# A change to a kernel

A Trainium2 kernel in raw Bass. Each change is traced through the code before it is run; then its result is given, and at the end why.

## The inputs

The reference program's inputs, by name, type and shape:

~~~text
x: float32 [16, 64, 256]
ctx_2048: float32 [16, 64, 256]
mask_BxS2_bk0: bool [16, 64]
g_xattn: float32 [2]
g_ffn: float32 [2]
L0_xattn_w: float32 [256]
L0_xattn_u: float32 [256]
L0_ffn_w_gate_up: float32 [2048, 256]
L0_ffn_w_proj: float32 [256, 1024]
L1_ffn_weight: float32 [256, 256]
L1_ffn_weight_scale: float32 []
L1_ffn_bias: float32 [256]
~~~

## The kernel

This version passes the check below. Parts that the changes do not touch are left out, as marked.

~~~python
from contextlib import ExitStack
import concourse.bass as bass
from concourse import mybir
from concourse.alu_op_type import AluOpType as ALU
ACT = mybir.ActivationFunctionType
AX_X = mybir.AxisListType.X
F32 = mybir.dt.float32
BF16 = mybir.dt.bfloat16
FP16 = mybir.dt.float16
U16 = mybir.dt.uint16
U32 = mybir.dt.uint32
U8 = mybir.dt.uint8
P = 128
LN_EPS = 1e-5
RMS_EPS = 2.0 ** -23
GROUP = 64
SCALE_MIN = 1e-8
WARM_UP = 10
WARM_LAST = 6
WARM_TURN = 8
BONUS_CAP = 60.0
FP8_MAX = 448.0
# ... lines 23 to 25 left out
MASKED = 1e30
def gated_blocks(nc, x, ctx_in, mask, g_xattn, g_ffn, w_decay, u_bonus, w_gate_up, w_proj,
                 w_lin, w_lin_scale, b_lin, out):
    B, T, C = x.shape
    H = w_proj.shape[1]
    NTOK = B * T
    TILES = NTOK // P
    CHUNKS = 2
    TPC = TILES // CHUNKS
    CT = TPC * P
    BPC = B // CHUNKS
    CH = C // P
    HT = H // P
    RG = 4
    PAIRS = 6
    UNITS = 2 * TILES
    PARTS = [(0, 2), (2, 2), (4, 2), (6, 1), (7, 1)]
    LOW_DVE = 8
    TANH_FROM = 11
    SPACE = [6, 7, 4, 5, 0]
    LAST = [(0, 2), (2, 2), (4, 2), (6, 1), (7, 1)]
    LAST_BANK = [1, 2, 3, 6, 5]
    X_PARTS = [(0, 2), (2, 2), (4, 2), (6, 2)]
    XN_BANKS = [(2, 3), (6, 7)]
    GU_PAIRS = 4
    QUANT_ORDER = [0, 1, 4, 2, 3, 5]
    SCALE_ROWS = 24
    SCALE_ROW = [0, 8, 4, 12, 16, 20]
    BLOCKS = SCALE_ROWS // 2
    WARM_FRONT = 6
    WARM_ROWS = 16
    GUARD_ROWS = 65
    X_PIECES = [(0, 2), (2, 4), (4, 8)]
    WQ_GATE, WQ_UP, WQ_PROJ = [1, 4], [2, 5], [3, 6]
    assert (C, T, H, CT) == (256, 64, 1024, 512)
    with ExitStack() as ctx:
        def sb(name, shape, dt=F32):
            return ctx.enter_context(nc.sbuf_tensor(name, shape, dt))
        def sem(name):
            return ctx.enter_context(nc.semaphore(name))
        ps = ctx.enter_context(nc.psum_tensor("ps", [P, 8, 512], F32))
        xs = sb("xs", [P, TILES, C])
# ... lines 68 to 74 left out
        wabs = sb("wabs", [P, PAIRS, 1024], BF16)
        wscale = sb("wscale", [P, PAIRS, 1024], BF16)
        wmask = sb("wmask", [P, 2, 1024], BF16)
        wsign = sb("wsign", [P, 2, 1024], BF16)
        ident = sb("ident", [P, P])
        sign_bits = sb("sign_bits", [P, 1], U32)
        group_sum = sb("group_sum", [P, BLOCKS, SCALE_ROWS], BF16)
        group_spread = sb("group_spread", [SCALE_ROWS, BLOCKS, P], BF16)
        neg_bf = sb("neg_bf", [P, P], BF16)
        scales = sb("scales", [SCALE_ROWS, 512], BF16)
        scale_max = sb("scale_max", [16, 1])
        wu_row = sb("wu_row", [2, C])
        gate_row = sb("gate_row", [1, 5])
        dec_ones = sb("dec_ones", [P, BPC * (T + 1)])
        minus_half = sb("minus_half", [P, TPC])
        t_row = sb("t_row", [GUARD_ROWS, CT], BF16)
        ngrow = sb("ngrow", [1, C])
        ngres = sb("ngres", [1, C])
        ngres2 = sb("ngres2", [1, C], BF16)
# ... lines 94 to 99 left out
        tg = sb("tg", [P, 4])
# ... lines 101 to 105 left out
        stats = sb("stats", [P, TILES, 6])
        mv = sb("mv", [P, 4, TILES, 2])
# ... lines 108 to 137 left out
        E = sb("E", [P, TILES, P])
# ... lines 139 to 156 left out
        ET = wp_raw[:, 0, :]
# ... lines 158 to 162 left out
        res = xs
        in_x = [sem("in_x0"), sem("in_x1"), sem("in_x2")]
# ... lines 165 to 175 left out
        rest_ready = sem("rest_ready")
# ... lines 177 to 181 left out
        ident_ready = sem("ident_ready")
        const_ready = sem("const_ready")
        group_0 = sem("group_0")
        spread_0 = sem("spread_0")
        group_ready = sem("group_ready")
        edges_ready = sem("edges_ready")
        dec_0 = sem("dec_0")
        dec_ready = sem("dec_ready")
        cols_ready = sem("cols_ready")
        decay_exp = sem("decay_exp")
        tg_ready = sem("tg_ready")
        guard_rows = sem("guard_rows")
        GV_ready = sem("GV_ready")
        vT_ready = sem("vT_ready")
        kT_ready = sem("kT_ready")
        ctxT_ready = sem("ctxT_ready")
        G_ready = sem("G_ready")
        den_ready = sem("den_ready")
        ln_den = sem("ln_den")
        inv_ready = sem("inv_ready")
        scan_ready = sem("scan_ready")
# ... lines 203 to 207 left out
        y_ready = sem("y_ready")
        yT_ready = sem("yT_ready")
        res_ready = [sem(f"res_ready{i}") for i in range(4)]
        mv_ready = [sem(f"mv_ready{i}") for i in range(4)]
        ve_ready = sem("ve_ready")
        rstd_ready = [sem(f"rstd_ready{i}") for i in range(4)]
        xn_ready = [sem(f"xn_ready{i}") for i in range(4)]
        xn_ready_act = sem("xn_ready_act")
        own_v = sem("own_v")
# ... lines 217 to 262 left out
        wl_f = sem("wl_f")
# ... lines 264 to 282 left out
        ROW_GROUPS = [0, 2, 1, 3]
        def unit(n):
            if n < 2 * TPC:
                return n % TPC, n // TPC
            return n // 2, n % 2
        def proj_at(i):
            bank = (4, 4, 5, 5, 4, 4, 5, 0)[i]
            o = 0 if i >= 6 else (i % 2) * C
            return ps[:, bank, o:o + C]
        def xn_bank(k):
            return ps[:, XN_BANKS[k // 2][k % 2], :].rearrange("p (c t) -> p c t", c=CH)
        def part_tile(q, j):
            o = (j % 2) * C
            return ps[:, SPACE[q], o:o + C]
        def by_half(a):
            return a.rearrange("p (c t) -> p c t", c=CH)
        def last_tokens(k):
            first, n = LAST[k]
            return slice(first * P, (first + n) * P)
        def xqt_block(k):
            return xqt[:, :, last_tokens(k)]
        def xqa_block(k):
            return xqa[:, :, last_tokens(k)]
        def xq_block(k):
            return xq[:, :, last_tokens(k)]
# ... lines 308 to 329 left out
        def _(pool):
            own = [0]
            def link(ins):
                own[0] += 1
                ins.then_inc(own_p, 1)
                pool.wait_ge(own_p, own[0])
# ... lines 336 to 351 left out
            def power_and_shift(stage, first, n, count):
                tiles = slice(first, first + n)
                pool.wait_ge(mv_ready[stage], count)
                link(pool.tensor_scalar(ve[:, stage, tiles], mv[:, stage, tiles, 1], LN_EPS, 1.0, ALU.add, ALU.mult))
                pool.tensor_tensor(rstd[:, stage, tiles], ve[:, stage, tiles], minus_half[:, 0:n],
                                   ALU.pow).then_inc(rstd_ready[stage], 1)
                link(pool.tensor_scalar(nmean[:, tiles], mv[:, stage, tiles, 0], -1.0, 0.0, ALU.mult, ALU.add))
                pool.wait_ge(rstd_ready[stage], count)
                pool.tensor_tensor(shift[:, tiles], nmean[:, tiles], rstd[:, stage, tiles],
                                   ALU.mult).then_inc(shift_ready, 1)
            def power(stage, first, n, count):
                tiles = slice(first, first + n)
                pool.wait_ge(mv_ready[stage], count)
                link(pool.tensor_scalar(ve[:, stage, tiles], mv[:, stage, tiles, 1], LN_EPS, 1.0, ALU.add, ALU.mult))
                pool.tensor_tensor(rstd[:, stage, tiles], ve[:, stage, tiles], minus_half[:, 0:n],
                                   ALU.pow).then_inc(rstd_ready[stage], 1)
# ... lines 368 to 370 left out
            pool.wait_ge(tg_ready, 2)
            pool.tensor_tensor(wls_tg[:, :], wls[:, :], tg[:, 3:4], ALU.mult).then_inc(wls_ready, 1)
            def weight_part(n):
                if n == 0:
                    pool.wait_ge(wl_f, 1)
                    ins = pool.tensor_scalar(wl_parts[:, 0, :, :], wl[:, :, :], 1.0, 0.0, ALU.mult, ALU.add)
                elif n == 1:
                    ins = pool.tensor_tensor(wl_res[:, 0, :, :], wl[:, :, :], wl_parts[:, 0, :, :], ALU.subtract)
                elif n == 2:
                    ins = pool.tensor_scalar(wl_parts[:, 1, :, :], wl_res[:, 0, :, :], 1.0, 0.0, ALU.mult, ALU.add)
                else:
                    ins = pool.tensor_tensor(wl_parts[:, 2, :, :], wl_res[:, 0, :, :], wl_parts[:, 1, :, :], ALU.subtract)
                ins.then_inc(wl_ready, 1)
            def mean_square(q):
                first, n = PARTS[q]
                tiles = slice(first, first + n)
                pool.wait_ge(sq_ready, 2 * (first + n) + (2 if q == 0 else 0))
                link(pool.tensor_tensor(msum[:, tiles], ssq[:, 0, tiles], ssq[:, 1, tiles], ALU.add))
                link(pool.tensor_scalar(msq[:, tiles], msum[:, tiles], 1.0 / H, rms_eps[:, 0:1], ALU.mult, ALU.add))
                link(pool.tensor_tensor(rinv[:, tiles], msq[:, tiles], minus_half[:, 0:n], ALU.pow))
                pool.tensor_scalar(rcoef[:, tiles], rinv[:, tiles], tg[:, 2:3], 0.0, ALU.mult,
                                   ALU.add).then_inc(rms_ready, 1)
# ... lines 393 to 399 left out
            pool.wait_ge(in_bias, 16)
            pool.tensor_scalar(bias_g[:, :], bias_bc[:, :], tg[:, 3:4], 0.0, ALU.mult, ALU.add).then_inc(bias_ready, 1)
            for n in range(4):
                if n > 0:
# ... lines 404 to 416 left out
        def _(act):
            act.dma_start(wu_row[0:1, :], w_decay.rearrange("(a c) -> a c", a=1)).then_inc(in_wu, 16)
            act.dma_start(wu_row[1:2, :], u_bonus.rearrange("(a c) -> a c", a=1)).then_inc(in_wu, 16)
            act.dma_start(gate_row[:, 0:2], g_xattn.rearrange("(a c) -> a c", a=1)).then_inc(in_gates, 16)
            act.dma_start(gate_row[:, 2:4], g_ffn.rearrange("(a c) -> a c", a=1)).then_inc(in_gates, 16)
            act.dma_start(gate_row[:, 4:5], w_lin_scale.rearrange("(a c) -> a c", a=1)).then_inc(in_gates, 16)
            act.preload_act_table_set("exp_and_others")
            act.wait_ge(gates_ps, 1)
            act.activation(tg[:, :], ps[:, 6, 0:4], ACT.Tanh).then_inc(tg_ready, 1)
            act.activation(wls[:, :], ps[:, 6, 4:5], ACT.Copy, scale=-1.0).then_inc(tg_ready, 1)
            act.preload_act_table_set("natural_log_exp_and_others")
            act.wait_ge(cols_ready, 2)
            act.activation(exp_out[:, :], exp_in[:, :], ACT.Exp).then_inc(decay_exp, 1)
            act.wait_ge(dec_0, 2)
            act.wait_ge(decay_exp, 1)
            for c in range(CH):
                act.activation(dec[:, c, :], dec_ones[:, :], ACT.Copy, scale=decay[:, c:c + 1]).then_inc(dec_ready, 1)
            def front_values(h):
                for c in range(CH):
                    act.wait_ge(vT_ready, CH * h + c + 1)
                    act.activation(ctxT[:, c, h * CT:(h + 1) * CT], ps[:, 2 + c, :], ACT.Copy).then_inc(ctxT_ready, 1)
            def front_keys(h):
                if h == 0:
                    act.wait_ge(edges_ready, 1)
                for c in range(CH):
                    k = CH * h + c
                    kps = ps[:, c, :].rearrange("p (b t) -> p b t", t=T)
                    act.wait_ge(kT_ready, k + 1)
                    act.activation(kv[:, k, 0, :, 1:T + 1], kps, ACT.Exp).then_inc(G_ready, 1)
            def invert(k):
                act.wait_ge(den_ready, k + 1)
                act.activation(den[:, k, :], den[:, k, :], ACT.Ln).then_inc(ln_den, 1)
                act.wait_ge(ln_den, k + 1)
                act.activation(den[:, k, :], den[:, k, :], ACT.Exp, scale=-1.0).then_inc(inv_ready, 1)
            def ln_apply(stage, first, n, count):
                act.wait_ge(shift_ready, count)
                for i in range(first, first + n):
                    ins = act.activation(xn[:, i, :], res[:, i, :], ACT.Identity, scale=rstd[:, stage, i:i + 1],
                                         bias=shift[:, i:i + 1])
                ins.then_inc(xn_ready_act, 1)
            def weights_in(p):
                act.wait_ge(wT_ps, p + 1)
                act.activation(wT[:, p, :], ps[:, 4 + 2 * (p % 2):6 + 2 * (p % 2), :].rearrange("p a b -> p (a b)"), ACT.Copy).then_inc(wT_ready, 1)
            def rest_in(n):
                p = QUANT_ORDER[n]
                act.wait_ge(rest_ps, n + 1)
                act.activation(wscale[:, p, :].rearrange("p (a b) -> p a b", a=2), ps[:, 6:8, :],
                               ACT.Copy).then_inc(rest_ready, 1)
            def xn_high(k):
                h, o = X_PARTS[k][0] // TPC, (X_PARTS[k][0] % TPC) * P
                act.wait_ge(xnT_ps, k + 1)
                act.activation(xhi[:, h, :, o:o + 2 * P], xn_bank(k), ACT.Copy).then_inc(xhi_ready, 1)
            def xn_low(k):
                h, o = X_PARTS[k][0] // TPC, (X_PARTS[k][0] % TPC) * P
                act.wait_ge(xleft_ps, k + 1)
                act.activation(xlo[:, h, :, o:o + 2 * P], xn_bank(k), ACT.Copy).then_inc(xlo_ready, 1)
            front_values(0)
            front_keys(0)
            weights_in(0)
            weights_in(1)
            front_values(1)
            weights_in(2)
            weights_in(3)
            invert(0)
            front_keys(1)
            weights_in(4)
            weights_in(5)
            invert(1)
            rest_in(0)
            rest_in(1)
            invert(2)
            ln_apply(1, 0, TPC // 2, 1)
            xn_high(0)
            xn_high(1)
            xn_low(0)
            xn_low(1)
            invert(3)
            act.preload_act_table_set("silu_and_others")
            def silu(n):
                act.wait_ge(gate_ps, n + 1)
                if n >= 2:
                    act.wait_ge(h_ready, n - 1)
                if n < TANH_FROM:
                    act.activation(sil[:, n % 2, :], ps[:, 0, :], ACT.Silu).then_inc(sil_ready, 1)
                else:
                    act.activation(sil[:, n % 2, :], ps[:, 0, :], ACT.Tanh, scale=0.5).then_inc(th_ready, 1)
            def square(n):
                i, f = unit(n)
                act.wait_ge(h_ready, n + 1)
                act.activation(sq[:, n % 2, :], hbuf[:, n % 2, :], ACT.Square, accum_out=ssq[:, f, i:i + 1]).then_inc(sq_ready, 1)
            def h_high(n):
                act.wait_ge(hT_ps, n + 1)
                act.activation(hhi[:, n % 2, :], ps[:, 3, :], ACT.Copy).then_inc(hhi_ready, 1)
            def h_low(n):
                act.wait_ge(left_ps, n + 1)
                act.activation(hlo[:, n % 2, :], ps[:, 3, :], ACT.Copy).then_inc(hlo_ready, 1)
            def linear_weight():
                act.wait_ge(wlT_ps, 1)
                act.wait_ge(wls_ready, 1)
                act.activation(wl[:, :, :].rearrange("p c o -> p (c o)"), ps[:, 7, :], ACT.Copy,
                               scale=wls_tg[:, 0:1]).then_inc(wl_f, 1)
            def channels_in(out, q, ps_sem, done):
                first, n = PARTS[q]
                act.wait_ge(ps_sem, q + 1)
                act.activation(out[:, :, first * P:(first + n) * P],
                               ps[:, SPACE[q], 0:CH * n * P].rearrange("p (c t) -> p c t", c=CH), ACT.Copy).then_inc(done, 1)
            def softmax_exp(q):
                first, n = PARTS[q]
                act.wait_ge(scs_ready, q + 1)
                act.wait_ge(E_0, 1)
                for s in range(2):
                    r = slice(64 * s, 64 * s + 64)
                    act.activation(E[r, first:first + n, 64 * s:64 * s + 64], scs[r, first:first + n, :],
                                   ACT.Exp).then_inc(E_ready, 1)
            def attn_in(q):
                first, n = PARTS[q]
                act.wait_ge(ET_ps, q + 1)
                act.activation(ET[:, first * P:(first + n) * P], ps[:, SPACE[q], 0:n * P], ACT.Copy).then_inc(ET_ready, 1)
            for n in range(UNITS):
                if n == TANH_FROM:
# ... lines 537 to 590 left out
            def magnitude(k, scale):
                act.activation(xqa_block(k), xn3T[:, :, last_tokens(k)], ACT.Abs, scale=scale[:, 0:1]).then_inc(xqa_ready, 1)
            def scaled(k):
                act.activation(xqt_block(k), xn3T[:, :, last_tokens(k)], ACT.Copy, scale=finv[:, 0:1]).then_inc(xqv_ready, 1)
# ... lines 595 to 604 left out
        def _(pe):
            def front_values(h):
                pe.wait_ge(in_ctx[h], 16)
                for c in range(CH):
                    if h > 0:
                        pe.wait_ge(ctxT_ready, CH * (h - 1) + c + 1)
                    for i in range(TPC):
                        t = pe.transpose(ps[:, 2 + c, i * P:(i + 1) * P],
                                         ctx_sb[:, h * TPC + i, c * P:(c + 1) * P], ident[:, :])
                    t.then_inc(vT_ready, 1)
            def front_keys(h):
# ... lines 616 to 619 left out
                for c in range(CH):
# ... lines 621 to 625 left out
                    mm = pe.matmul(ps[:, c, :], ngparts[0:GUARD_ROWS, c * P:(c + 1) * P], t_row[0:GUARD_ROWS, :],
                                   start=False, stop=True, skip_group_check=True)
                    mm.then_inc(kT_ready, 1)
            def weight_transposes(p):
                if p < GU_PAIRS:
# ... lines 631 to 646 left out
            def weight_sums(p):
                if p == 0:
                    pe.wait_ge(wT_ready, PAIRS)
                    pe.wait_ge(group_ready, 2)
                pe.wait_ge(wabs_ready, p + 1)
                for a in range(2):
                    mm = pe.matmul(ps[0:SCALE_ROWS, 6, :], group_sum[:, SCALE_ROW[p] // 2 + a, :],
                                   wabs[:, p, a * 512:(a + 1) * 512], start=(p == 0 and a == 0),
                                   stop=(p == PAIRS - 1 and a == 1), skip_group_check=True)
                mm.then_inc(wsum_ps, 1)
            def weight_rest(n):
                p = QUANT_ORDER[n]
                if n == 0:
                    pe.wait_ge(wT_ready, PAIRS)
                    pe.wait_ge(spread_ready, 1)
                    pe.wait_ge(neg_ready, 2)
                else:
                    pe.wait_ge(rest_ready, n)
                pe.wait_ge(wsc_ready, 1)
                pe.wait_ge(wabs_ready, p + 1)
                for a in range(2):
                    bank = 6 + a
                    pe.matmul(ps[:, bank, :], group_spread[:, SCALE_ROW[p] // 2 + a, :], scales[:, :],
                              start=True, stop=False)
                    mm = pe.matmul(ps[:, bank, :], neg_bf[:, :], wabs[:, p, a * 512:(a + 1) * 512], start=False, stop=True)
                mm.then_inc(rest_ps, 1)
            def spread_scales():
                pe.wait_ge(scale_max_ready, 1)
                t = pe.transpose(ps[:, 4, 0:16], scale_max[:, :].broadcast_to([16, P]), ident[0:16, 0:16])
                t.then_inc(gspread_ps, 1)
            def spread_greatest():
                pe.wait_ge(xn3T_ready, 2)
                pe.wait_ge(amax_ready, 1)
                pe.transpose(ps[:, 7, 0:P], amax1[:, :].broadcast_to([P, P]), ident[:, :]).then_inc(aspread_ps, 1)
            def y_back(h):
                pe.wait_ge(y_ready, CH * (h + 1))
                if h == 0:
                    pe.wait_ge(ctxT_ready, CHUNKS * CH)
                else:
                    pe.wait_ge(rest_ready, PAIRS)
                    pe.wait_ge(wl_f, 1)
                for i in range(TPC):
                    for c in range(CH):
                        o = (i % 2) * C + c * P
                        t = pe.transpose(ps[:, XN_BANKS[h][i // 2], o:o + P], y[:, CH * h + c, i * P:(i + 1) * P], ident[:, :])
                    if i % 2:
                        t.then_inc(yT_ready, 1)
            def ffn_in(k):
                first, n = X_PARTS[k]
                bank = XN_BANKS[k // 2][k % 2]
                pe.wait_ge(res_ready[1], (1, 1, 2, 3)[k])
                if k == 0:
                    pe.wait_ge(xn_ready_act, 1)
                else:
                    pe.wait_ge(xn_ready[1], k)
                for c in range(CH):
                    for i in range(n):
                        o = (c * n + i) * P
                        t = pe.matmul(ps[:, bank, o:o + P], xn[:, first + i, c * P:(c + 1) * P], ident[:, :],
                                      start=(c == 0 and i == 0), stop=False, is_transpose=True, skip_group_check=True)
                t.then_inc(xnT_ps, 1)
            def ffn_in_left(k):
                first, n = X_PARTS[k]
                h, o = first // TPC, (first % TPC) * P
                pe.wait_ge(xhi_ready, k + 1)
                pe.matmul(xn_bank(k), neg_ident[:, :], xhi[:, h, :, o:o + n * P], start=False, stop=True,
                          skip_group_check=True).then_inc(xleft_ps, 1)
            def channel_major(stage, q, ready):
                first, n = PARTS[q]
                if stage == 2:
                    pe.wait_ge(xn_ready[2], q + 1)
                    if q < 2:
                        pe.wait_ge(xlo_ready, q + 3)
                elif q < 2:
                    pe.wait_ge(xn_ready_act, q + 2)
                else:
                    pe.wait_ge(xn_ready[3], q - 1)
                for c in range(CH):
                    for i in range(n):
                        o = (c * n + i) * P
                        t = pe.transpose(ps[:, SPACE[q], o:o + P], xn[:, first + i, c * P:(c + 1) * P], ident[:, :])
                t.then_inc(ready, 1)
            def products(n, up):
                i, f = unit(n)
                h, o = i // TPC, (i % TPC) * P
                bank = 1 + n % 2 if up else 0
                for c in range(CH):
                    w = wT[:, 2 * f + up, c * 512:(c + 1) * 512]
                    pe.matmul(ps[:, bank, :], xhi[:, h, c, o:o + P], w, start=(c == 0), stop=False)
                    mm = pe.matmul(ps[:, bank, :], xlo[:, h, c, o:o + P], w, start=False, stop=(c == CH - 1))
                return mm
            def gate(n):
                if n == 0:
                    pe.wait_ge(G_ready, CHUNKS * CH)
                    pe.wait_ge(xlo_ready, 2)
                    pe.wait_ge(wq_ready, WQ_GATE[0])
                if n == TPC:
                    pe.wait_ge(wq_ready, WQ_GATE[1])
                if n == 2 * TPC:
                    pe.wait_ge(xlo_ready, 3)
                if n == 3 * TPC:
                    pe.wait_ge(xlo_ready, 4)
                if n >= 1:
                    pe.wait_ge(sil_ready, n)
                products(n, 0).then_inc(gate_ps, 1)
            def up(n):
                if n == 0:
                    pe.wait_ge(wq_ready, WQ_UP[0])
                if n == TPC:
                    pe.wait_ge(wq_ready, WQ_UP[1])
                if n >= 2:
                    pe.wait_ge(h_ready, n - 1)
                products(n, 1).then_inc(up_ps, 1)
            def h_back(n):
                pe.wait_ge(h_ready, n + 1)
                if n >= 1:
                    pe.wait_ge(hlo_ready, n)
                for j in range(4):
                    t = pe.matmul(ps[:, 3, j * P:(j + 1) * P], hbuf[:, n % 2, j * P:(j + 1) * P], ident[:, :],
                                  start=(j == 0), stop=False, is_transpose=True, skip_group_check=True)
                t.then_inc(hT_ps, 1)
            def h_left(n):
                pe.wait_ge(hhi_ready, n + 1)
                pe.matmul(ps[:, 3, :], neg_ident[:, :], hhi[:, n % 2, :], start=False, stop=True,
                          skip_group_check=True).then_inc(left_ps, 1)
            def project(n):
                i, f = unit(n)
                if n == 0:
                    pe.wait_ge(gmax_done, 1)
                    pe.wait_ge(wT_ready, PAIRS)
                    pe.wait_ge(wq_ready, WQ_PROJ[0])
                if n == TPC:
                    pe.wait_ge(wq_ready, WQ_PROJ[1])
                if n == 8:
                    pe.wait_ge(res_ready[2], 1)
                if n == 12:
                    pe.wait_ge(res_ready[2], 2)
                if n == 14:
                    pe.wait_ge(sil_ready, UNITS)
# ... lines 786 to 792 left out
                if f == 1:
                    mm.then_inc(proj_ps, 1)
            def scores(q):
                first, n = PARTS[q]
                pe.wait_ge(qT_ready, q + 1)
                for i in range(n):
                    for s in range(2):
                        r = (first + i) * P + 64 * s
                        for c in range(CH):
                            mm = pe.matmul(ps[64 * s:64 * s + 64, SPACE[q], i * T:(i + 1) * T],
                                           qT[:, c, r:r + 64], ctxT[:, c, r:r + 64],
                                           start=(c == 0), stop=(c == CH - 1))
                mm.then_inc(sc_ps, 1)
            def probs_back(q):
                first, n = PARTS[q]
                pe.wait_ge(E_ready, 2 * (q + 1))
                pe.wait_ge(sc_read, q + 1)
                for i in range(n):
                    t = pe.transpose(ps[:, SPACE[q], i * P:(i + 1) * P], E[:, first + i, :], ident[:, :])
                t.then_inc(ET_ps, 1)
            def attend(q):
                first, n = PARTS[q]
                pe.wait_ge(ET_ready, q + 1)
                for i in range(n):
                    mm = pe.matmul(part_tile(q, i), ET[:, (first + i) * P:(first + i + 1) * P],
                                   ctx_sb[:, first + i, :], start=True, stop=True)
                mm.then_inc(att_ps, 1)
            def linear_weight():
                pe.wait_ge(in_wlin, 16)
                pe.wait_ge(rest_ready, PAIRS)
                for c in range(CH):
                    for o in range(2):
                        t = pe.transpose(ps[:, 7, c * C + o * P:c * C + (o + 1) * P],
                                         wlin_raw[:, o, c * P:(c + 1) * P], ident[:, :])
                t.then_inc(wlT_ps, 1)
            def residual_back(k):
                first, n = LAST[k]
                pe.wait_ge(res_ready[3], k + 1)
                if k == 0:
                    pe.wait_ge(bias_ready, 1)
# ... lines 833 to 842 left out
                for i in range(n):
                    pe.matmul(ps[:, LAST_BANK[k], i * C:(i + 1) * C], ident[:, :], res[:, first + i, :], start=False,
                              stop=False, skip_group_check=True)
            def keep_warm(n, bank, data):
                if bank == 7:
                    pe.wait_ge(xn3T_ready, 2)
                if bank == 4:
                    pe.wait_ge(xn3T_ready, 3)
                for _ in range(n):
                    pe.matmul(ps[:, bank, :], neg_bf[:, :], data[:, 0, 0:512], start=True, stop=True)
            pe.wait_ge(ident_ready, 1)
            for _ in range(WARM_ROWS):
                pe.transpose(ps[:, 7, 0:P], ident[:, :], ident[:, :])
# ... lines 856 to 867 left out
            pe.wait_ge(cols_ready, 2)
            pe.wait_ge(tg_ready, 2)
            weight_transposes(0)
            weight_transposes(1)
            front_values(1)
            weight_transposes(2)
            weight_transposes(3)
            front_keys(1)
            weight_transposes(4)
            weight_transposes(5)
            pe.wait_ge(neg_ready, 2)
            pe.wait_ge(wabs_ready, 1)
            pe.wait_ge(G_ready, CHUNKS * CH)
            keep_warm(WARM_FRONT, 0, wabs)
            for p in range(PAIRS):
                weight_sums(p)
            y_back(0)
            weight_rest(0)
            weight_rest(1)
            spread_scales()
            ffn_in(0)
            ffn_in(1)
            ffn_in_left(0)
            ffn_in_left(1)
            weight_rest(2)
            for n in range(UNITS + 2):
# ... lines 894 to 972 left out
        def _(dve):
            own = [0]
            def step(ins):
                own[0] += 1
                ins.then_inc(own_v, 1)
                return own[0]
            def after(count):
                dve.wait_ge(own_v, count)
            def ln_stats(stage, first, n):
                last = None
                for i in range(first, first + n):
                    if stage == 0 and (i, i + 2) in X_PIECES:
                        dve.wait_ge(in_x[i // 2], 16)
                    now = step(dve.bn_stats(stats[:, i, :], res[:, i, :]))
                    if i > first:
                        after(last)
                        step(dve.bn_aggr(mv[:, stage, i - 1, :], stats[:, i - 1, :]))
                    last = now
                after(last)
                dve.bn_aggr(mv[:, stage, first + n - 1, :], stats[:, first + n - 1, :]).then_inc(mv_ready[stage], 1)
            def ln_apply(stage, first, n, count):
                dve.wait_ge(mv_ready[stage], count)
                dve.wait_ge(rstd_ready[stage], count)
                for i in range(first, first + n):
                    ins = dve.tensor_scalar(xn[:, i, :], res[:, i, :], mv[:, stage, i, 0:1], rstd[:, stage, i:i + 1],
                                            ALU.subtract, ALU.mult)
                ins.then_inc(xn_ready[stage], 1)
            def wkv_product(k):
                h, c = k // CH, k % CH
                v = ctxT[:, c, h * CT:(h + 1) * CT].rearrange("p (b t) -> p b t", t=T)
                dve.wait_ge(ctxT_ready, k + 1)
                dve.wait_ge(G_ready, k + 1)
                dve.tensor_tensor(kv[:, k, 1, :, 1:T + 1], kv[:, k, 0, :, 1:T + 1], v, ALU.mult).then_inc(GV_ready, 1)
            def wkv_scan(k):
                c = k % CH
                if k < CH:
                    dve.wait_ge(dec_ready, c + 1)
                dve.wait_ge(GV_ready, k + 1)
                for w in range(2):
                    scan = dve.tensor_tensor_scan(sums[:, k, w, :, :].rearrange("p b t -> p (b t)"), dec[:, c, :],
                                                  kv[:, k, w, :, :].rearrange("p b t -> p (b t)"), 0.0, ALU.mult, ALU.add)
                scan.then_inc(scan_ready, 1)
            def wkv_bonus(k):
                c = k % CH
                dve.wait_ge(scan_ready, k + 1)
                for w in range(2):
                    ins = dve.scalar_tensor_tensor(out=ratio[:, w, k, :].rearrange("p (b t) -> p b t", t=T),
                                                   in0=kv[:, k, w, :, 1:T + 1], scalar=gain[:, c:c + 1],
                                                   in1=sums[:, k, w, :, 0:T], op0=ALU.mult, op1=ALU.add)
                    ins.then_inc(den_ready if w == 0 else Rv_ready, 1)
            def den_scan(k):
                dve.wait_ge(G_ready, k + 1)
                dve.tensor_tensor_scan(sums[:, k, 0, :, :].rearrange("p b t -> p (b t)"), dec[:, k % CH, :],
                                       kv[:, k, 0, :, :].rearrange("p b t -> p (b t)"), 0.0, ALU.mult,
                                       ALU.add).then_inc(den_scanned, 1)
            def den_bonus(k):
                c = k % CH
                dve.wait_ge(den_scanned, k - CH + 1)
                dve.scalar_tensor_tensor(out=den[:, k, :].rearrange("p (b t) -> p b t", t=T),
                                         in0=kv[:, k, 0, :, 1:T + 1], scalar=gain[:, c:c + 1],
                                         in1=sums[:, k, 0, :, 0:T], op0=ALU.mult, op1=ALU.add).then_inc(den_ready, 1)
            def num_scan(k):
                dve.wait_ge(GV_ready, k + 1)
                dve.tensor_tensor_scan(sums[:, k, 1, :, :].rearrange("p b t -> p (b t)"), dec[:, k % CH, :],
                                       kv[:, k, 1, :, :].rearrange("p b t -> p (b t)"), 0.0, ALU.mult,
                                       ALU.add).then_inc(scan_ready, 1)
            def num_bonus(k):
                c = k % CH
                dve.wait_ge(scan_ready, k + 1)
                dve.scalar_tensor_tensor(out=y[:, k, :].rearrange("p (b t) -> p b t", t=T),
                                         in0=kv[:, k, 1, :, 1:T + 1], scalar=gain[:, c:c + 1],
                                         in1=sums[:, k, 1, :, 0:T], op0=ALU.mult, op1=ALU.add).then_inc(Rv_ready, 1)
            def wkv(k):
                wkv_product(k)
                wkv_scan(k)
                wkv_bonus(k)
            def wkv_out(k):
                dve.wait_ge(Rv_ready, k + 1)
                dve.wait_ge(inv_ready, k + 1)
                dve.tensor_tensor(y[:, k, :], y[:, k, :], den[:, k, :], ALU.mult).then_inc(y_ready, 1)
            def residual(stage, first, n, src, coef, count):
                for i in range(n):
                    ins = dve.scalar_tensor_tensor(out=res[:, first + i, :], in0=src(i),
                                                   scalar=coef(first + i), in1=res[:, first + i, :],
                                                   op0=ALU.mult, op1=ALU.add)
                ins.then_inc(res_ready[stage], 1)
                dve.wait_ge(res_ready[stage], count)
            def mix_out():
                dve.wait_ge(tg_ready, 1)
                dve.wait_ge(yT_ready, 2)
                residual(1, 0, TPC, lambda i: ps[:, XN_BANKS[0][i // 2], (i % 2) * C:(i % 2 + 1) * C], lambda i: tg[:, 0:1], 1)
            def mix_pair(k):
                dve.wait_ge(yT_ready, k + 1)
                residual(1, 2 * k, 2, lambda i: ps[:, XN_BANKS[1][k - 2], i * C:(i + 1) * C], lambda i: tg[:, 0:1], k)
            def weights_abs(p):
                dve.wait_ge(wT_ready, p + 1)
                dve.tensor_scalar(wabs[:, p, :].bitcast(U16), wT[:, p, :].bitcast(U16), 0x7FFF, None,
                                  ALU.bitwise_and).then_inc(wabs_ready, 1)
            def weights_scale():
                dve.wait_ge(wsum_ps, PAIRS)
                dve.tensor_scalar(scales[:, :], ps[0:SCALE_ROWS, 6, :], 1.0 / GROUP, SCALE_MIN,
                                  ALU.mult, ALU.max).then_inc(wsc_ready, 1)
            def greatest_scales():
                dve.wait_ge(wsc_ready, 1)
                dve.tensor_reduce(scale_max[:, :], scales[0:16, :], AX_X, ALU.max).then_inc(scale_max_ready, 1)
            def quant_sign(p):
                n = QUANT_ORDER.index(p)
                b = n % 2
                dve.wait_ge(wmag_ready, n + 1)
                dve.scalar_tensor_tensor(out=wT[:, p, :].bitcast(U32), in0=wT[:, p, :].bitcast(U32), scalar=sign_bits[:, 0:1],
                                         in1=wmask[:, b, :].bitcast(U32), op0=ALU.bitwise_and,
                                         op1=ALU.bitwise_or).then_inc(wq_ready, 1)
            def quant_here_0(p):
                n = QUANT_ORDER.index(p)
                b = n % 2
                dve.wait_ge(rest_ready, n + 1)
                if n >= 2:
                    dve.wait_ge(wq_ready, n - 1)
                dve.tensor_tensor(wsign[:, b, :], wscale[:, p, :], wabs[:, p, :], ALU.is_lt).then_inc(own_mask, 1)
                dve.tensor_tensor(wmask[:, b, :], wabs[:, p, :], wscale[:, p, :], ALU.add).then_inc(own_mask, 1)
            def quant_here_1(p):
                n = QUANT_ORDER.index(p)
                b = n % 2
                dve.wait_ge(own_mask, 2 * n + 2)
                dve.tensor_tensor(wmask[:, b, :], wmask[:, b, :], wsign[:, b, :], ALU.mult).then_inc(wmag_ready, 1)
            def quant_here(p):
                quant_here_0(p)
                quant_here_1(p)
            def gate_product(n):
                b = n % 2
                dve.wait_ge(th_ready, n - TANH_FROM + 1)
                dve.scalar_tensor_tensor(out=sil[:, b, :], in0=sil[:, b, :], scalar=1.0, in1=ps[:, 0, :],
                                         op0=ALU.add, op1=ALU.mult).then_inc(sil_ready, 1)
            def h_low(n):
                dve.wait_ge(hhi_ready, n + 1)
                dve.tensor_tensor(hlo[:, n % 2, :], ps[:, 3, :], hhi[:, n % 2, :], ALU.subtract).then_inc(hlo_ready, 1)
# ... lines 1109 to 1121 left out
            def ffn_out(q):
                first, n = PARTS[q]
                dve.wait_ge(rms_ready, q + 1)
                dve.wait_ge(proj_ps, first + n)
                residual(2, first, n, lambda i: proj_at(first + i), lambda i: rcoef[:, i:i + 1], q + 1)
# ... lines 1127 to 1140 left out
            def masks():
                dve.wait_ge(in_mask, 32)
                dve.tensor_scalar(mask_f[:, :, :], mask_u8[:, :, :], 1.0, 0.0, ALU.mult, ALU.add).then_inc(mask_f_ready, 1)
                dve.memset(E[:, :, :], 0.0).then_inc(E_0, 1)
                dve.wait_ge(mask_f_ready, 1)
                dve.tensor_scalar(mask_add[:, :, :], mask_f[:, :, :], -1.0, MASKED, ALU.add, ALU.mult).then_inc(mask_ready, 1)
            def softmax_out(q):
                first, n = PARTS[q]
                tiles = slice(first, first + n)
                dve.wait_ge(E_ready, 2 * (q + 1))
                after(step(dve.tensor_reduce(ssum[:, tiles], E[:, tiles, :], AX_X, ALU.add)))
                after(step(dve.reciprocal(sinv[:, tiles], ssum[:, tiles])))
                after(step(dve.scalar_tensor_tensor(out=scoef[:, tiles], in0=sinv[:, tiles], scalar=tg[:, 1:2],
                                                    in1=valid[:, tiles], op0=ALU.mult, op1=ALU.mult)))
            def attn_out(q):
                first, n = PARTS[q]
                dve.wait_ge(att_ps, q + 1)
                residual(3, first, n, lambda j: part_tile(q, j), lambda i: scoef[:, i:i + 1], q + 1)
            def part_stats(stage, q):
                ln_stats(stage, *PARTS[q])
            def part_apply(stage, q):
                ln_apply(stage, *PARTS[q], q + 1)
            def greatest(q):
                first, n = PARTS[q]
                if q < 2:
                    dve.wait_ge(xn_ready_act, q + 2)
                else:
                    dve.wait_ge(xn_ready[3], q - 1)
                return step(dve.tensor_reduce(amax[:, q:q + 1], xn[:, first:first + n, :].rearrange("p i c -> p (i c)"),
                                              AX_X, ALU.max, apply_absolute_value=True))
            dve.memset(sign_bits[:, :], 0x80008000)
            dve.memset(ngparts[:, :], 0.0).then_inc(guard_rows, 1)
            dve.memset(group_sum[:, :, :], 0.0).then_inc(group_0, 1)
            dve.wait_ge(group_0, 1)
            diagonal = group_sum.rearrange("p k m -> p (k m)")
            for s in range(2):
                dve.memset(diagonal[64 * s:64 * s + 64, s:s + (BLOCKS - 1) * (SCALE_ROWS + 2) + 1:SCALE_ROWS + 2],
                           1.0).then_inc(group_ready, 1)
            dve.wait_ge(ident_ready, 1)
            dve.tensor_scalar(neg_ident[:, :], ident[:, :], -1.0, None, ALU.mult).then_inc(neg_ready, 1)
            dve.tensor_scalar(neg_bf[:, :], ident[:, :], -1.0, None, ALU.mult).then_inc(neg_ready, 1)
            def power_of_two():
                dve.wait_ge(gspread_ps, 1)
                dve.tensor_reduce(gmax_all[:, :], ps[:, 4, 0:16].rearrange("p (g n) -> p g n", g=2), AX_X,
                                  ALU.max).then_inc(gmax_done, 1)
                dve.wait_ge(gmax_done, 1)
                after(step(dve.tensor_tensor(prod[:, :], gmax_all[:, 0:1], gmax_all[:, 1:2], ALU.mult)))
                after(step(dve.tensor_scalar(pexp[:, :].bitcast(mybir.dt.uint32), prod[:, :].bitcast(mybir.dt.uint32),
                                             0x7F800000, None, ALU.bitwise_and)))
                after(step(dve.reciprocal(prod[:, :], pexp[:, :])))
                after(step(dve.tensor_scalar(pscale[:, :], prod[:, :], 0.25, None, ALU.mult)))
                dve.tensor_scalar(rms_eps[:, :], pscale[:, :], pscale[:, 0:1], RMS_EPS, ALU.mult, ALU.mult)
# ... lines 1193 to 1197 left out
            n1 = step(dve.tensor_scalar(guard[:, :], wcol, 0.0, None, ALU.max))
            dve.tensor_scalar(exp_in[:, 0:CH], wcol, 0.0, None, ALU.min).then_inc(cols_ready, 1)
            dve.tensor_scalar(ngrow[:, :], wu_row[0:1, :], -1.0, 0.0, ALU.mult, ALU.min).then_inc(guard_rows, 1)
            after(n1)
# ... lines 1202 to 1214 left out
            ln_apply(0, 0, TPC, 1)
            dve.wait_ge(in_x[2], 16)
            ln_stats(0, TPC, TPC)
            wkv(0)
            ln_apply(0, TPC, TPC, 2)
            weights_abs(0)
            wkv(1)
            weights_abs(1)
            wkv_out(0)
            for p in range(2, PAIRS):
                weights_abs(p)
            wkv_out(1)
            den_scan(2)
            weights_scale()
            mix_out()
            ln_stats(1, 0, TPC)
            den_bonus(2)
            greatest_scales()
            ln_apply(1, TPC // 2, TPC // 2, 1)
            den_scan(3)
            den_bonus(3)
            quant_here(0)
            quant_sign(0)
            quant_here(1)
            quant_sign(1)
            power_of_two()
            for n in range(UNITS):
                ffn_mul(n)
# ... lines 1243 to 1276 left out
                if n == 8:
                    part_apply(2, 0)
                    masks()
                    dve.tensor_reduce(valid[:, :], mask_f[:, :, :], AX_X, ALU.max)
                    dve.tensor_scalar(pscale_half[:, :], pscale[:, :], 0.5, None, ALU.mult).then_inc(halved, 1)
                if n == 9:
                    ffn_out(1)
# ... lines 1284 to 1352 left out
_INS = ['x', 'ctx_2048', 'mask_BxS2_bk0', 'g_xattn', 'g_ffn', 'L0_xattn_w', 'L0_xattn_u', 'L0_ffn_w_gate_up',
        'L0_ffn_w_proj', 'L1_ffn_weight', 'L1_ffn_weight_scale', 'L1_ffn_bias']
_OUTS = [((16, 64, 256), 'float32')]
def kernel(**inputs):
# ... lines 1357 to 1362 left out
    for name in _INS:
# ... lines 1364 to 1367 left out
        args.append(nc.dram_tensor(f"in_{name}_dram", a.shape, _mybir.dt.from_np(a.dtype), kind="ExternalInput").ap())
    for i, (shape, dtype) in enumerate(_OUTS):
        dt = _mybir.dt.from_np(_np.dtype(dtype))
        args.append(nc.dram_tensor(f"out_{i}_dram", shape, dt, kind="ExternalOutput").ap())
# ... lines 1372 to 1376 left out
~~~

## The check

Each version is built for the chip and then run in the instruction-level simulator with its race detector on. The run must end, and the outputs must be finite and agree with the reference within bounds. A version can fail by a data race, a semaphore race, a deadlock, NaN or inf, wrong values, a read of memory that it has not written, or a refusal by the build. The simulator fills memory that was never written with NaN and refuses most reads of bytes that still belong to an earlier tile. The race detector takes semaphore waits and drains, with what follows from them, as order. Queue order serves between TensorE's matmuls and transposes, except in the row-tile case below; on another engine it does not order a compute instruction's write after an earlier compute instruction's read, whatever the distance. It also counts as data races, when nothing orders them, two engines on one PSUM bank and 32-partition quadrant, reads included; two matmuls from different row tiles of one tiling mode into one bank and quadrant; and two Pool instructions in which different Q7 cores both read or both write the same 16 partitions, the cores being counted from each operand's start partition. A wait on an engine's compute instruction covers its earlier compute instructions. Most reads of SBUF or PSUM bytes last written under another tensor's name are refused, padding included.

## Change 1, to the kernel above

~~~diff
--- before.py
+++ after.py
@@ -81,6 +81,7 @@
         group_sum = sb("group_sum", [P, BLOCKS, SCALE_ROWS], BF16)
         group_spread = sb("group_spread", [SCALE_ROWS, BLOCKS, P], BF16)
         neg_bf = sb("neg_bf", [P, P], BF16)
+        ident_tg = sb("ident_tg", [P, P])
         scales = sb("scales", [SCALE_ROWS, 512], BF16)
         scale_max = sb("scale_max", [16, 1])
         wu_row = sb("wu_row", [2, C])
@@ -190,6 +191,9 @@
         cols_ready = sem("cols_ready")
         decay_exp = sem("decay_exp")
         tg_ready = sem("tg_ready")
+        ident_tg_ready = sem("ident_tg_ready")
+        mix_ps = sem("mix_ps")
+        mix_ready = sem("mix_ready")
         guard_rows = sem("guard_rows")
         GV_ready = sem("GV_ready")
         vT_ready = sem("vT_ready")
@@ -425,6 +429,9 @@
             act.activation(tg[:, :], ps[:, 6, 0:4], ACT.Tanh).then_inc(tg_ready, 1)
             act.activation(wls[:, :], ps[:, 6, 4:5], ACT.Copy, scale=-1.0).then_inc(tg_ready, 1)
             act.preload_act_table_set("natural_log_exp_and_others")
+            act.wait_ge(ident_ready, 1)
+            act.wait_ge(tg_ready, 1)
+            act.activation(ident_tg[:, :], ident[:, :], ACT.Copy, scale=tg[:, 0:1]).then_inc(ident_tg_ready, 1)
             act.wait_ge(cols_ready, 2)
             act.activation(exp_out[:, :], exp_in[:, :], ACT.Exp).then_inc(decay_exp, 1)
             act.wait_ge(dec_0, 2)
@@ -462,6 +469,9 @@
                 act.wait_ge(rest_ps, n + 1)
                 act.activation(wscale[:, p, :].rearrange("p (a b) -> p a b", a=2), ps[:, 6:8, :],
                                ACT.Copy).then_inc(rest_ready, 1)
+            def mix_in(b):
+                act.wait_ge(mix_ps, b + 1)
+                act.activation(res[:, 2 * b:2 * b + 2, :].rearrange("p i c -> p (i c)"), ps[:, b, :], ACT.Copy).then_inc(mix_ready, 1)
             def xn_high(k):
                 h, o = X_PARTS[k][0] // TPC, (X_PARTS[k][0] % TPC) * P
                 act.wait_ge(xnT_ps, k + 1)
@@ -482,14 +492,18 @@
             weights_in(4)
             weights_in(5)
             invert(1)
+            mix_in(0)
+            mix_in(1)
             rest_in(0)
             rest_in(1)
-            invert(2)
-            ln_apply(1, 0, TPC // 2, 1)
+            act.wait_ge(mix_ready, 2)
+            ln_apply(1, 0, 2, 1)
+            ln_apply(1, 2, 2, 1)
             xn_high(0)
             xn_high(1)
             xn_low(0)
             xn_low(1)
+            invert(2)
             invert(3)
             act.preload_act_table_set("silu_and_others")
             def silu(n):
@@ -680,25 +694,41 @@
                 pe.transpose(ps[:, 7, 0:P], amax1[:, :].broadcast_to([P, P]), ident[:, :]).then_inc(aspread_ps, 1)
             def y_back(h):
                 pe.wait_ge(y_ready, CH * (h + 1))
-                if h == 0:
-                    pe.wait_ge(ctxT_ready, CHUNKS * CH)
-                else:
-                    pe.wait_ge(rest_ready, PAIRS)
-                    pe.wait_ge(wl_f, 1)
+                pe.wait_ge(rest_ready, PAIRS)
+                pe.wait_ge(wl_f, 1)
                 for i in range(TPC):
                     for c in range(CH):
                         o = (i % 2) * C + c * P
                         t = pe.transpose(ps[:, XN_BANKS[h][i // 2], o:o + P], y[:, CH * h + c, i * P:(i + 1) * P], ident[:, :])
                     if i % 2:
                         t.then_inc(yT_ready, 1)
+            def mix_x():
+                pe.wait_ge(in_x[0], 16)
+                pe.wait_ge(in_x[1], 16)
+                pe.wait_ge(G_ready, CHUNKS * CH)
+                for i in range(TPC):
+                    o = (i % 2) * C
+                    pe.matmul(ps[:, i // 2, o:o + C], ident[:, :], xs[:, i, :], start=(i % 2 == 0), stop=False,
+                              skip_group_check=True)
+            def mix_y():
+                pe.wait_ge(y_ready, CH)
+                pe.wait_ge(ident_tg_ready, 1)
+                for i in range(TPC):
+                    for c in range(CH):
+                        o = (i % 2) * C + c * P
+                        mm = pe.matmul(ps[:, i // 2, o:o + P], y[:, c, i * P:(i + 1) * P], ident_tg[:, :], start=False,
+                                       stop=(i % 2 == 1 and c == CH - 1), skip_group_check=True)
+                    if i % 2:
+                        mm.then_inc(mix_ps, 1)
             def ffn_in(k):
                 first, n = X_PARTS[k]
                 bank = XN_BANKS[k // 2][k % 2]
-                pe.wait_ge(res_ready[1], (1, 1, 2, 3)[k])
-                if k == 0:
-                    pe.wait_ge(xn_ready_act, 1)
+                if k < 2:
+                    pe.wait_ge(ctxT_ready, CHUNKS * CH)
+                    pe.wait_ge(xn_ready_act, k + 1)
                 else:
-                    pe.wait_ge(xn_ready[1], k)
+                    pe.wait_ge(res_ready[1], k - 1)
+                    pe.wait_ge(xn_ready[1], k - 1)
                 for c in range(CH):
                     for i in range(n):
                         o = (c * n + i) * P
@@ -718,7 +748,7 @@
                     if q < 2:
                         pe.wait_ge(xlo_ready, q + 3)
                 elif q < 2:
-                    pe.wait_ge(xn_ready_act, q + 2)
+                    pe.wait_ge(xn_ready_act, q + 3)
                 else:
                     pe.wait_ge(xn_ready[3], q - 1)
                 for c in range(CH):
@@ -737,7 +767,8 @@
                 return mm
             def gate(n):
                 if n == 0:
-                    pe.wait_ge(G_ready, CHUNKS * CH)
+                    pe.wait_ge(mix_ready, 2)
+                    pe.wait_ge(mv_ready[1], 1)
                     pe.wait_ge(xlo_ready, 2)
                     pe.wait_ge(wq_ready, WQ_GATE[0])
                 if n == TPC:
@@ -878,10 +909,10 @@
             pe.wait_ge(neg_ready, 2)
             pe.wait_ge(wabs_ready, 1)
             pe.wait_ge(G_ready, CHUNKS * CH)
-            keep_warm(WARM_FRONT, 0, wabs)
+            mix_x()
             for p in range(PAIRS):
                 weight_sums(p)
-            y_back(0)
+            mix_y()
             weight_rest(0)
             weight_rest(1)
             spread_scales()
@@ -1057,13 +1088,22 @@
                                                    op0=ALU.mult, op1=ALU.add)
                 ins.then_inc(res_ready[stage], 1)
                 dve.wait_ge(res_ready[stage], count)
-            def mix_out():
-                dve.wait_ge(tg_ready, 1)
-                dve.wait_ge(yT_ready, 2)
-                residual(1, 0, TPC, lambda i: ps[:, XN_BANKS[0][i // 2], (i % 2) * C:(i % 2 + 1) * C], lambda i: tg[:, 0:1], 1)
+            def mix_stats():
+                last = None
+                for i in range(TPC):
+                    if i % 2 == 0:
+                        dve.wait_ge(mix_ps, i // 2 + 1)
+                    o = (i % 2) * C
+                    now = step(dve.bn_stats(stats[:, i, :], ps[:, i // 2, o:o + C]))
+                    if i > 0:
+                        after(last)
+                        step(dve.bn_aggr(mv[:, 1, i - 1, :], stats[:, i - 1, :]))
+                    last = now
+                after(last)
+                dve.bn_aggr(mv[:, 1, TPC - 1, :], stats[:, TPC - 1, :]).then_inc(mv_ready[1], 1)
             def mix_pair(k):
-                dve.wait_ge(yT_ready, k + 1)
-                residual(1, 2 * k, 2, lambda i: ps[:, XN_BANKS[1][k - 2], i * C:(i + 1) * C], lambda i: tg[:, 0:1], k)
+                dve.wait_ge(yT_ready, k - 1)
+                residual(1, 2 * k, 2, lambda i: ps[:, XN_BANKS[1][k - 2], i * C:(i + 1) * C], lambda i: tg[:, 0:1], k - 1)
             def weights_abs(p):
                 dve.wait_ge(wT_ready, p + 1)
                 dve.tensor_scalar(wabs[:, p, :].bitcast(U16), wT[:, p, :].bitcast(U16), 0x7FFF, None,
@@ -1163,7 +1203,7 @@
             def greatest(q):
                 first, n = PARTS[q]
                 if q < 2:
-                    dve.wait_ge(xn_ready_act, q + 2)
+                    dve.wait_ge(xn_ready_act, q + 3)
                 else:
                     dve.wait_ge(xn_ready[3], q - 1)
                 return step(dve.tensor_reduce(amax[:, q:q + 1], xn[:, first:first + n, :].rearrange("p i c -> p (i c)"),
@@ -1226,11 +1266,9 @@
             wkv_out(1)
             den_scan(2)
             weights_scale()
-            mix_out()
-            ln_stats(1, 0, TPC)
+            mix_stats()
             den_bonus(2)
             greatest_scales()
-            ln_apply(1, TPC // 2, TPC // 2, 1)
             den_scan(3)
             den_bonus(3)
             quant_here(0)
~~~

### Trace

1. The hunks in order:
   - New SBUF tensor `ident_tg` [128,128] fp32.
   - New semaphores `ident_tg_ready`, `mix_ps`, `mix_ready`.
   - ScalarE writes `ident_tg` from `ident`, scaled by `tg[:, 0:1]`.
   - New ScalarE `mix_in(b)`: PSUM bank b to `res` tiles 2b and 2b+1.
   - ScalarE order: `mix_in(0)`, `mix_in(1)` after `invert(1)`; two `ln_apply` calls cover tiles 0 to 3; `invert(2)` moves behind `xn_low(1)`.
   - `y_back` loses its h == 0 branch; `mix_x` and `mix_y` are new on TensorE, banks 0 and 1.
   - `ffn_in`, `channel_major` and `greatest` get new counts on `xn_ready_act`, `res_ready[1]`, `xn_ready[1]`.
   - `gate(0)` waits on `mix_ready` and `mv_ready[1]` in place of `G_ready`.
   - `keep_warm(WARM_FRONT, 0, wabs)` and `y_back(0)` give way to `mix_x()` and `mix_y()`.
   - VectorE: `mix_out` becomes `mix_stats`, reading banks 0 and 1; `mix_pair` counts drop; the stage 1 `ln_stats` and VectorE's `ln_apply` for tiles 2 and 3 go.

2. Who writes `ident_tg` before its read? ScalarE waits `ident_ready` 1 and `tg_ready` 1, then writes all 128×128 elements with a per-partition scale. TensorE waits `ident_tg_ready` 1 in `mix_y`. The operands are SBUF to SBUF, legal for ScalarE. `tg` is written by the Tanh whose increment is the awaited one.

3. Are the values meant by `mix_y` right? `y[:, c, i*P:(i+1)*P]` is the stationary operand, channels by tokens; `ident_tg` is channels by channels with tg on the diagonal. The Trainium skill's TensorE page gives `lhsT.T @ rhs`, so the output is tokens by channels, y times tg. For i=0, c=0 the output is bank 0 columns 0:128; for i=3, c=1 it is bank 1 columns 384:512. `mix_x` puts x into columns 0:256 and 256:512 by an identity matmul. The sum is x + tg·y, what `mix_out` computed.

4. Does the start flag spoil a half of the bank? `start=(i % 2 == 0)` clears bank 0's bits at i=0 and bank 1's at i=2. At i=1 the bits of columns 256:512 are clear, so the write overwrites. No later start falls in these banks before `mix_y`, which therefore adds. That agrees with the PSUM page's rule of a first flag only on the first matmul in the bank.

5. Are banks 0 and 1 free at `mix_x`? Their earlier users shown are `front_keys`, read by ScalarE's Exp with `G_ready`; `pe.wait_ge(G_ready, CHUNKS * CH)` is 4, all four reads. The removed `keep_warm` wrote only bank 0 and nothing read it. `xs` tiles 0 to 3 are covered by `in_x[0]` and `in_x[1]`.

6. Does the moved order deadlock? `mix_y` needs `y_ready` 2, from `wkv_out(0)` and `wkv_out(1)`, which need `inv_ready` 2 from `invert(0)`, `invert(1)`; both precede `mix_in` on ScalarE. Then `mix_ps` reaches 1 after i=1 and 2 after i=3. `rest_in(0)` needs `rest_ps`, which needs `wsc_ready` from `weights_scale`, ahead of `mix_stats` on VectorE. `ln_apply(1, 0, 2, 1)` needs `shift_ready` 1, from Pool after `mv_ready[1]` 1, which `mix_stats` gives. No cycle through these lines. `invert(2)` needs only `den_bonus(2)`, which waits on nothing that ScalarE does later; `num` outputs that need `inv_ready` come later on VectorE in lines left out.

7. Does `shift` hold tiles 2 and 3? `power_and_shift` writes `rstd` and `shift` over the same slice, and the old VectorE apply of tiles 2 and 3 needed `rstd_ready[1]` 1 from it. The call itself is left out; nothing printed contradicts four tiles.

8. Counts. `xn_ready_act` now gains 2 in stage 1, so `ffn_in` waits 1 and 2, and stage 3 waits q + 3, that is 3 and 4. `res_ready[1]` now comes only from `mix_pair(2)` and `mix_pair(3)`: 1 and 2, matched by `k - 1`. `yT_ready` now comes only from `y_back(1)`: 1 and 2, also `k - 1`. `xn_ready[1]` loses one increment and its waits drop by one.

9. `res` is overwritten by `mix_in`. Its earlier readers are the stage 0 statistics and apply on VectorE, ahead of the `y_ready` increments in VectorE's stream and ordered through their waits, and TensorE's `mix_x`, ahead of `mix_ps`. ScalarE's `ln_apply` reads `res` only after `act.wait_ge(mix_ready, 2)`. The removed `dve.wait_ge(tg_ready, 1)` is replaced through `mix_ps`, since `mix_y` waited for `ident_tg_ready`, which follows the wait for `tg_ready`.

10. Who reads banks 0 and 1 after `mix_ps`, and can two engines be there at once? ScalarE: `act.wait_ge(mix_ps, b + 1)` and then the Copy of `ps[:, b, :]`, all 128 partitions. VectorE: `dve.wait_ge(mix_ps, i // 2 + 1)` and then `dve.bn_stats(stats[:, i, :], ps[:, i // 2, o:o + C])`, all 128 partitions of the same bank. With `mix_ps` at 1, `mix_in(0)` reads bank 0 while `bn_stats` for i=0 and i=1 reads bank 0. At 2, `mix_in(1)` and `bn_stats` for i=2, i=3 do the same in bank 1.

11. Does anything order these reads? `mix_stats` contains no wait on `mix_ready`. ScalarE's first wait that depends on `mix_stats` is `shift_ready` in `ln_apply`, after both `mix_in` calls. VectorE's preceding waits are `wsum_ps` in `weights_scale` and `G_ready` in `den_scan(2)`, neither of which follows from `mix_in`. VectorE's first dependence on ScalarE past `mix_in` is `rest_ready` in `quant_here(0)`, after `mix_stats`. So no chain exists in either direction. The new waits in `gate(0)`, `mix_ready` 2 and `mv_ready[1]` 1, protect against TensorE's next write only.

12. Is a read against a read harmless? The PSUM page says a ScalarE read and a VectorE read on one bank and quadrant raise the collision, and the check counts reads included. All four quadrants of banks 0 and 1 are shared.

13. Weighing: arithmetic, flags, counts and progress hold on the printed lines. The unordered ScalarE and VectorE reads of bank 0 follow the same `mix_ps` increment and nothing separates them on any schedule; bank 1 repeats it. No earlier fault was found, so the forecast is a PSUM bank conflict between `mix_in(0)` and the first `bn_stats` of `mix_stats`.

Verdict before the run: it fails with a data race (chance of passing: 4 in 100).

### Result

The version failed with a data race.

~~~text
PsumBankConflict: PSUM bank conflict (core 0): Activation READ(ps) and the earlier DVE READ(ps) both use PSUM bank 0, partitions 0-31, and nothing orders them: the earlier instruction is DVE instruction #63 and engine Activation is only synchronized with DVE instructions through #59.
Prior Instruction I-1563 : DVE BNStats out=[dt.float32@stats_set+6:[[48, 128], [1, 6]]] in=[dt.float32@ps_set+256:[[4096, 128], [1, 256]]]  update:S[own_v]++1
Current Instruction I-278 : ACT Activation wait:S[mix_ps]>=1 out=[dt.float32@xs_set:[[2048, 128], [1, 512]]] in=[dt.float32@ps_set:[[4096, 128], [1, 512]], 0, 1, 0] func=ActivationFunctionType.Copy  update:S[mix_ready]++1
~~~

## Trying a fix

Steps 10 to 13 found this fault: ScalarE's I-278 is `mix_in(0)`, and DVE #63, I-1563 at offset 256, is `bn_stats` for i=1. ScalarE knows VectorE only through #59. Bank 1 repeats it. `mix_stats` must wait for each bank's copy, which `mix_ready` already announces.

~~~diff
--- before.py
+++ after.py
@@ -1093,5 +1093,5 @@
                 for i in range(TPC):
                     if i % 2 == 0:
-                        dve.wait_ge(mix_ps, i // 2 + 1)
+                        dve.wait_ge(mix_ready, i // 2 + 1)
                     o = (i % 2) * C
                     now = step(dve.bn_stats(stats[:, i, :], ps[:, i // 2, o:o + C]))
~~~

`mix_ready` reaches b + 1 when the copy of bank b completes, after `mix_ps` b + 1, so both reads of each bank become ordered and the matmul results remain covered. Both `mix_in` calls precede every ScalarE wait that depends on `mix_stats`, so no printed cycle arises. No count or space changes. The remaining risk is a second fault behind the first, in left-out lines that use the moved inversions or the changed counts. Chance of passing: 83 in 100.

The patched version passed the check.

The pass confirms that making `bn_stats` wait on `mix_ready` closes the conflict in both banks, and that no second fault lay behind it in the simulator; the patched version was not run on a chip. It cures the fault: each bank's copy now ends before the statistics read that bank. It gives up the overlap of those two reads, which the rule forbids, and it fixes their order: the statistics of a bank can no longer come before its copy. No other printed place shows the slip.

## Why change 1 failed

The check's statement counts two engines' reads of one bank and 32-partition quadrant as a conflict when nothing orders them, and the PSUM page of the Trainium skill counts them as one when they happen at once. Before the change, VectorE's `mix_out` alone read the transposed `y` of these tiles in PSUM, and it wrote the mixed result to `res` in SBUF. A chip would be exposed too: the page measured ScalarE-read against VectorE-read as raising `PSUM_COLLISION`, with mostly wrong data. Whether these two reads overlap on a chip was not measured.

The trace in hindsight. Steps 10 and 11 decided it. Step 13 predicted the conflict between `mix_in(0)` and "the first `bn_stats`"; the message names the i = 1 one, with the same cause and bank. Step 6 is false in "`invert(2)` needs only `den_bonus(2)`": in the changed order it follows `ln_apply` and `xn_low(1)` on ScalarE's queue, so it also waits behind `shift_ready` and `xleft_ps`; no cycle follows in the printed lines. Step 7 rested on the left-out call of `power_and_shift`, and step 5 partly on left-out `front_keys` lines. The pass of the patched version settles the doubts on counts and progress for the simulator.

To carry over. When a change lets two engines access one PSUM bank in the same 32-partition quadrant, reads included, check that the two accesses are ordered, by a wait or through a chain of waits; a wait of each reader on the producing matmul does not order the readers against each other.
